# A change to a kernel

A Trainium2 kernel in raw Bass. Each change is traced through the code before it is run; then its result is given, and at the end why.

## The inputs

From the reference program:

~~~python
kernel_name = 'mk_xattn_ffn_d1_seqx_r8_af38a8'
~~~

The reference program's inputs, by name, type and shape:

~~~text
x: float32 [16, 256, 128]
ctx_1024: float32 [16, 1601, 128]
L0_xattn_q_w: float32 [128, 128]
L0_xattn_q_b: float32 [128]
L0_xattn_k_w: float32 [128, 128]
L0_xattn_k_b: float32 [128]
L0_xattn_v_w: float32 [128, 128]
L0_xattn_v_b: float32 [128]
L0_xattn_o_w: float32 [128, 128]
L0_xattn_o_b: float32 [128]
L0_ffn_router_w: float32 [8, 128]
L0_ffn_w1: float32 [8, 128, 512]
L0_ffn_w2: float32 [8, 512, 128]
~~~

## The kernel

This version passes the check below. Parts that the changes do not touch are left out, as marked.

~~~python
from contextlib import ExitStack
import numpy as np
import concourse.bass as bass
from concourse import mybir
F32 = mybir.dt.float32
F32R = mybir.dt.float32r
BF16 = mybir.dt.bfloat16
I32 = mybir.dt.int32
U32 = mybir.dt.uint32
ALU = mybir.AluOpType
ACT = mybir.ActivationFunctionType
AX = mybir.AxisListType.X
P = 128
BATCHES = 16
TOKENS = 256
CONTEXT = 1601
DIM = 128
HEADS = 16
HD = DIM // HEADS
BLOCK = 64
TILES = TOKENS // P
GROUPS = HEADS // 4
UNITS = GROUPS * TILES
EXPERTS = 8
HIDDEN = 512
# ... lines 26 to 33 stand in the diff
MASKED = -1e30
FAR = float(1 << 20)
# ... lines 36 to 39 left out
CONST_ROWS = P - FLAG_ROW
MASK_ROW = 64
# ... lines 42 to 48 stand in the diff
EXPERT = P + 4 * TOKENS
LIMIT = EXPERT + 8
# ... lines 51 to 53 left out
WQ, WQR, WK, WKR, WV, WO, WR = (n * DIM for n in range(7))
WEIGHTS = WR + EXPERTS
# ... lines 56 to 61 stand in the diff
        return [(4 * c + t, t * P, min(P, CHUNKS[c] - t * P)) for t in range(-(-CHUNKS[c] // P))]
    def full_tiles(c):
        return [t for t in tiles_of(c) if t[2] == P]
    es = ExitStack()
    with es:
        def sb(name, shape, dt=F32):
            return es.enter_context(nc.sbuf_tensor(name, shape, dt))
        def two(name, shape, dt=F32):
            return [sb(f"{name}{n}", shape, dt) for n in range(2)]
        def sem(name):
            return es.enter_context(nc.semaphore(name))
        bank = [es.enter_context(nc.psum_tensor(f"bank{n}", [P, 512], F32)) for n in range(8)]
# ... lines 74 to 81 left out
        ident = cst[:, IDENT:IDENT + P]
# ... lines 83 to 106 left out
        probs = two("probs", [P, 512])
        csb = two("csb", [P, GROUPS, TOKENS])
        recip = two("recip", [P, HEADS])
        ctxn = sb("ctxn", [P, TILES, DIM])
        ctxT = sb("ctxT", [P, TOKENS])
        xres = two("xres", [P, TILES, DIM])
        x1 = two("x1", [P, TILES, DIM])
        stats2 = sb("stats2", [P, TILES, 6])
        mv2 = sb("mv2", [P, TILES, 2])
# ... lines 116 to 122 stand in the diff
        top_index = sb("top_index", [P, TILES, 8], U32)
        chosen = sb("chosen", [P, 2, TILES, EXPERTS])
        both16 = sb("both16", [P, TILES, EXPERTS], BF16)
        place = sb("place", [P, TILES, EXPERTS])
        over = sb("over", [P, TILES, EXPERTS])
        place2 = sb("place2", [P, TILES, EXPERTS])
# ... lines 129 to 138 stand in the diff
        number = sb("number", [P, 11])
        share = sb("share", [P, 11])
        total = two("total", [P, 11])
        w1raw = two("w1raw", [P, HIDDEN])
        w2raw = two("w2raw", [P, FC, DIM])
        w1p = two("w1p", [P, 2, HIDDEN], F32R)
# ... lines 145 to 172 stand in the diff
            n = per if n is None else n
            if isinstance(batch, int):
                if batch >= BATCHES:
                    batch, n = BATCHES - 1, per
                if batch * per + n <= 0:
                    return
            eng.wait_ge(S[name], batch * per + n)
        def after_same(eng, name, per, par, pair, ahead):
            n = pair + (par + ahead) // 2
            if not isinstance(n, int) or n >= 0:
                eng.wait_ge(S[f"{name}{(par + ahead) % 2}"], n * per + per)
# ... lines 184 to 186 left out
        def apart(eng, name):
            eng.sem_inc(S[name], 1)
        def on(batch):
            return not isinstance(batch, int) or 0 <= batch < BATCHES
        FIRST, LOOP, END, LAST = -4, 2, 10, 18
# ... lines 192 to 199 left out
        def experts(eng, body):
            for e in range(EXPERTS):
                body(e, e % 2)
        def chunk_done(eng, name, per, e, c, n=None):
            n = per if n is None else n
            v = (e * NCH + c) * per + n
            if isinstance(e, int) and v <= 0:
                return
# ... lines 208 to 214 stand in the diff
                if not on(j):
                    return
                after(sp, "xn1_s", 2, j - 2)
                apart(sp, "past_sp")
                after(sp, "stats1_s", 2, j - 1)
                apart(sp, "past_sp")
                sp.dma_start(xin[par][:], x[j, :, :].rearrange("(t p) c -> p t c", p=P)).then_inc(S["x_in"], 16)
            def load_context(j, par):
# ... lines 223 to 226 left out
                sp.dma_start(cin[par][:], ctx_in[j, 0:TOKENS, :].rearrange("(t p) c -> p t c", p=P)).then_inc(S["c_in"], 16)
            load_x(0, 0)
            load_context(0, 0)
            sp.dma_start(cst[:], consts).then_inc(S["consts_in"], 16)
            sp.dma_start(wts[:], weights).then_inc(S["consts_in"], 16)
            sp.dma_start(cbias[:], col_bias).then_inc(S["consts_in"], 16)
            sp.dma_start(rbias[:], row_bias.unsqueeze(0).to_broadcast([P, DIM])).then_inc(S["consts_in"], 16)
            sp.dma_start(cst16[:], consts16).then_inc(S["consts_in"], 16)
            sp.dma_start(mask_rows[MASK_ROW:P, 0, :], q_rows[MASK_ROW - FLAG_ROW:, :]).then_inc(S["masks_in"], 16)
            sp.dma_start(mask_rows[MASK_ROW:P, 1:3, :], k_rows[MASK_ROW - FLAG_ROW:, :, :]).then_inc(S["masks_in"], 16)
            load_x(1, 1)
            for n in range(2):
                sp.dma_start(scr_q[n, FLAG_ROW:MASK_ROW, :].rearrange("r (h t) -> r h t", h=HEADS),
                             q_rows[0:MASK_ROW - FLAG_ROW, :].unsqueeze(1).to_broadcast(
                                 [MASK_ROW - FLAG_ROW, HEADS, TOKENS])).then_inc(S["pack_rows_in"], 16)
                for v in range(2):
# ... lines 243 to 258 stand in the diff
                to = (scr_q, scr_k)[s][par, 0:FLAG_ROW, :].rearrange("(n d) (h t) -> (d h) n t", n=PAIRS, h=HEADS)
                if s == 0:
                    for quarter in range(4):
                        after(sp, f"packed{quarter}", 32, j - 2)
                        apart(sp, "past_sp")
                    after(sp, "part3", 1, j)
                    apart(sp, "past_sp")
                    for part, at, times in ((0, 0, 3), (1, 3, 2), (2, 5, 1)):
# ... lines 267 to 269 left out
                else:
                    for at, run in ((0, 3), (3, 2), (5, 1)):
                        sp.dma_start(to[:, at:at + run, :], parts[:, 0:run, 1, :]).then_inc(S["scr_w"], 16)
# ... lines 273 to 294 left out
            def body(k, par, pair):
                other = 1 - par
                if isinstance(k, int) and k == -2:
                    sp.wait_ge(S["pack_rows_in"], PACK_ROWS)
# ... lines 299 to 303 left out
                if not (isinstance(k, int) and k == FIRST):
                    if not (isinstance(k, int) and k == FIRST + 1):
                        load_context(k + 4, par)
# ... lines 307 to 316 stand in the diff
                    after(sp, "xr_in", 16, k - 1)
# ... lines 318 to 325 stand in the diff
                    return
                if not isinstance(e, int) or e >= 2:
                    sp.wait_ge(S["tags_s"], (e - 1) * 2)
                    apart(sp, "past_sp")
                chunk_done(sp, "xt2_mm", 1, e - 1, 0)
                apart(sp, "past_sp")
                start = e * QUEUE
                full = queues[bass.ds(start, 10 * P), :].rearrange("(p t) c -> p t c", t=10)
                if isinstance(e, int) and e == 0:
                    sp.dma_start(xs[par][:, 0:4, :], full[:, 0:4, :]).then_inc(S["xs_first"], 16)
                    sp.dma_start(xs[par][:, 4:10, :], full[:, 4:10, :]).then_inc(S["xs_rest"], 16)
                else:
                    sp.dma_start(xs[par][:, 0:10, :], full).then_inc(S["xs_in"], 16)
                sp.dma_start(xs[par][0:USED - 10 * P, 10, :],
                             queues[bass.ds(start + 10 * P, USED - 10 * P), :]
                             ).then_inc(S["xs_rest" if isinstance(e, int) and e == 0 else "xs_in"], 16)
            def load_weights(e, par):
                if isinstance(e, int) and e >= EXPERTS:
                    return
                if not isinstance(e, int) or e >= 2:
                    sp.wait_ge(S["w_lo"], (e - 1) * 2)
                    apart(sp, "past_sp")
                if not isinstance(e, int) or e >= 1:
                    sp.wait_ge(S["w_hi"], e * 2)
                    apart(sp, "past_sp")
                sp.dma_start(w1raw[par][:], w1[e, :, :]).then_inc(S["w_in"], 16)
                sp.dma_start(w2raw[par][:], w2[e, :, :].rearrange("(c f) h -> f c h", f=P)).then_inc(S["w_in"], 16)
            load_weights(0, 0)
            sp.wait_ge(S["xs_cleared"], 2)
# ... lines 355 to 373 stand in the diff
                return nc.tensor.matmul(o, l, r, start=start, stop=stop)
            ab, bb, cb = bank[0:2], bank[2:4], bank[4]
            m0, m1, m2 = bank[5:8]
            def readers(k, *waits):
                for name, per, batch, n in (waits if isinstance(k, int) else waits[-1:]):
# ... lines 379 to 396 left out
            def scores_by_query(j, par, u):
# ... lines 398 to 403 left out
                for hj in range(4):
                    for odd in range(2):
                        i, h = 2 * i2 + odd, 4 * hg + hj
                        ks = max(0, BLOCK * (i - 1))
                        last = mm(ab[u % 2][BLOCK * odd:BLOCK * odd + BLOCK, hj * P:(hj + 1) * P],
                                  q_pack[par][:, h, BLOCK * i:BLOCK * (i + 1)], k_pack[par][:, odd, h, ks:ks + P])
                last.then_inc(S["a_mm"], 1)
            def scores_by_key(j, par, u):
# ... lines 412 to 417 left out
                for hj in range(4):
                    for odd in range(2):
                        i, h = 2 * i2 + odd, 4 * hg + hj
                        ks = max(0, BLOCK * (i - 1))
                        last = mm(bb[u % 2][:, hj * P + odd * BLOCK:hj * P + (odd + 1) * BLOCK],
                                  k_pack[par][:, odd, h, ks:ks + P], q_pack[par][:, h, BLOCK * i:BLOCK * (i + 1)])
                last.then_inc(S["b_mm"], 1)
            def weigh_values(j, par, u):
# ... lines 426 to 433 left out
                for odd in range(2):
                    i = 2 * i2 + odd
                    for hj in range(4):
                        col = (hg % 2) * TOKENS + BLOCK * i
                        last = mm(cb[32 * hj:32 * hj + 32, col:col + BLOCK],
# ... lines 439 to 441 left out
            def values(k, par):
                j = k + 1
                if on(j):
                    m0_read(k, 0)
                    after(pe, "xct_s", 1, j)
                    for a in range(3):
                        last = mm(m0[:, a * P:(a + 1) * P], xcT[1 - par][:, TOKENS + BLOCK * a:TOKENS + BLOCK * a + P],
# ... lines 449 to 457 left out
            def inputs_across(k, par):
                j = k + 3
                if on(j):
# ... lines 461 to 465 left out
                    for t in range(TILES):
                        last = nc.tensor.transpose(m1[:, (2 + t) * P:(3 + t) * P], cin[1 - par][:, t, :], ident)
# ... lines 468 to 475 left out
            def context_across(k, par, t):
                j = k - 1
                if on(j):
                    (m0_read if t == 0 else m1_read)(k, 1 + t)
                    after(pe, "csb_s", 2, j)
                    for g in range(GROUPS):
                        last = nc.tensor.transpose((m0, m1)[t][:, g * P:(g + 1) * P],
                                                   csb[1 - par][:, g, t * P:(t + 1) * P], ident)
                    last.then_inc(S["ct_mm"], 1)
            def body(k, par, pair):
                if isinstance(k, int) and k == -1:
                    pe.wait_ge(S["obias_s"], 1)
                for u in range(UNITS):
# ... lines 489 to 500 left out
                    if u == 2:
                        if on(k - 2):
                            m2_read(k, 0)
                            after(pe, "xn2_s", 2, k - 2)
                            for t in range(TILES):
                                last = nc.tensor.transpose(m2[:, t * P:(t + 1) * P], rows[par][:, 0, t, 0:DIM], ident)
# ... lines 507 to 509 left out
                        if on(k - 2):
                            m2_read(k, 1)
                            for t in range(TILES):
                                last = mm(m2[:, t * EXPERTS:(t + 1) * EXPERTS], xn2T[:, t * P:(t + 1) * P],
# ... lines 514 to 520 left out
                    if u == 5:
                        if on(k - 1):
                            m1_read(k, 4)
                            after(pe, "norm_s", 2, k - 1)
                            for t in range(TILES):
                                last = nc.tensor.transpose(m1[:, t * P:(t + 1) * P], ctxn[:, t, :], ident)
# ... lines 527 to 535 left out
                    if u == 6 and on(k - 1):
# ... lines 537 to 541 left out
                        for t in range(TILES):
                            last = mm(m2[:, t * P:(t + 1) * P], ctxT[:, t * P:(t + 1) * P], wts[:, WO:WO + DIM], False, t == TILES - 1)
# ... lines 544 to 551 left out
            up, downs, xt, yt = bank[0:4], (bank[4], bank[7]), bank[5], bank[6]
            def rows_across(e, par, c):
# ... lines 554 to 565 left out
                for t, col, n in tiles_of(c):
                    last = nc.tensor.transpose(xt[:, col:col + n], xs[par][0:n, t, 0:DIM], ident[0:n, 0:n])
                last.then_inc(S["xt2_mm"], 1)
            def hidden(e, par, c, sp_):
                n = CHUNKS[c]
                chunk_done(pe, "xt_lo", 1, e, c)
                if c == 0:
                    pe.wait_ge(S["w_lo"], 2 * e + 2)
                for f in range(FC):
                    chunk_done(pe, "h_hi", FC, e, c - 1, f + 1)
                    for i, (a, b) in enumerate(((0, 0), (1, 0), (0, 1))):
                        last = mm(up[f][:, 0:n], w1p[par][:, a, f * P:(f + 1) * P], xTp[sp_][:, b, 0:n], i == 0, i == 2)
                    last.then_inc(S["up_mm"], 1)
            def out_of_hidden(e, par, c, sp_):
# ... lines 580 to 587 stand in the diff
                        last = mm(down[:, 0:n], w2p[par][:, a, f, :], hidp[sp_][:, b, f, 0:n],
                                  f == 0 and i == 0, f == FC - 1 and i == 2)
                last.then_inc(S["down_mm"], 1)
# ... lines 591 to 597 stand in the diff
                first = isinstance(e, int) and e == 0
# ... lines 599 to 605 stand in the diff
                    else:
                        rows_across(e + 1, 1 - par, 0)
                    if c >= 1:
# ... lines 609 to 617 stand in the diff
            pe.wait_ge(S["scattered0"], BATCHES // 2 * 2 * TILES * 16)
            for n in range(10):
                mm(up[3][:], wts[:, WO:WO + DIM], wts[:, 0:512])
            rows_across(0, 0, 0)
            experts(pe, body2)
# ... lines 623 to 638 stand in the diff
            m0, m1, m2 = bank[5:8]
# ... lines 640 to 645 left out
            def copy_sums(j, par, p):
# ... lines 647 to 650 left out
                nc.scalar.copy(csb[par][:, 2 * p:2 * p + 2, :].rearrange("p g t -> p (g t)"), cb[:]).then_inc(S["csb_s"], 1)
# ... lines 652 to 704 left out
            up, downs, xt = bank[0:4], (bank[4], bank[7]), bank[5]
            def split_rows(e, c, s):
# ... lines 707 to 710 left out
                nc.scalar.copy(xTp[s][:, 0, 0:CHUNKS[c]], xt[:, 0:CHUNKS[c]]).then_inc(S["xt_hi"], 1)
            def split_weights(e, par):
                if isinstance(e, int) and e >= EXPERTS:
                    return
                act.wait_ge(S["w_in"], 32 * e + 32)
                chunk_done(act, "down_mm", 1, e - 2, NCH - 1)
                nc.scalar.copy(w1p[par][:, 0, :], w1raw[par][:]).then_inc(S["w_hi"], 1)
                nc.scalar.copy(w2p[par][:, 0, :, :], w2raw[par][:]).then_inc(S["w_hi"], 1)
# ... lines 719 to 728 stand in the diff
            split_rows(0, 0, 0)
            def body2(e, par):
                first = isinstance(e, int) and e == 0
                for c in range(NCH):
                    s = (par * NCH + c) % 2
                    for f in range(FC):
                        if f == 2:
                            if c < NCH - 1:
# ... lines 737 to 756 left out
        def _(dve):
# ... lines 758 to 807 left out
            def norm2(k, par, n):
# ... lines 809 to 823 left out
                else:
                    after(dve, "mv2_s", 2, j)
                    after(dve, "rstd2_s", 1, j - 1)
                    v.tensor_scalar(var2[:], mv2[:, :, 1], EPS, None, ALU.add).then_inc(S["var2_s"], 1)
            def normalise_result(k, par, pair, t):
                j = k - 2
                if not on(j):
                    return
# ... lines 832 to 838 stand in the diff
                j = k - 2
                if not on(j):
                    return
                dve.wait_ge(S["tags_set"], 6)
# ... lines 843 to 849 stand in the diff
                    return
                sums = [m[:].rearrange("p (h c) -> p h c", c=32) for m in (m0, m1)]
                for t in range(TILES):
# ... lines 853 to 855 left out
                    v.reciprocal(recip[t][:], sums[t][:, :, HD]).then_inc(S["rec_s"], 1)
# ... lines 857 to 871 left out
            def route(k, par, n):
# ... lines 873 to 875 left out
                def done(ins):
                    ins.then_inc(S["router"], 1)
# ... lines 878 to 894 left out
                    v.tensor_tensor(diff[:], top[:, :, 1], top[:, :, 0], ALU.subtract).then_inc(S["top_s"], 1)
# ... lines 896 to 903 left out
                    v.tensor_tensor(both16[:], chosen[:, 0, :, :], chosen[:, 1, :, :], ALU.add).then_inc(S["both_s"], 1)
# ... lines 905 to 913 left out
                    v.tensor_tensor(count[:], count[:], m0[:, 16:24], ALU.add).then_inc(S["ranked"], 1)
# ... lines 915 to 926 left out
                        v.tensor_tensor(index[par][:], sums[:], nowhere[par][:], ALU.min).then_inc(S["gate_s"], 1)
# ... lines 928 to 935 left out
                v.tensor_tensor(rbias[:], rbias[:], cb[:, 0:DIM], ALU.add).then_inc(S["obias_s"], 1)
# ... lines 937 to 940 left out
                    v.tensor_copy(rbias16[:, 0, :], rbias[:]).then_inc(S["bias_s"], 1)
                    dve.wait_ge(S["bias_s"], 1)
                    v.tensor_tensor(rbias_rest[:, 0, :], rbias[:], rbias16[:, 0, :], ALU.subtract).then_inc(S["bias_s"], 1)
                    dve.wait_ge(S["bias_s"], 2)
                    v.tensor_copy(rbias16[:, 1, :], rbias_rest[:, 0, :]).then_inc(S["bias_s"], 1)
# ... lines 946 to 1006 left out
            xt, yt = bank[5], bank[6]
# ... lines 1008 to 1013 left out
            def rest_of_weights(e, par):
# ... lines 1015 to 1019 left out
                v.tensor_tensor(w2p[par][:, 1, :, :], w2raw[par][:], w2p[par][:, 0, :, :].bitcast(F32), ALU.subtract
                                ).then_inc(S["w_lo"], 1)
            def tags(e, par):
                if isinstance(e, int) and e == 0:
                    dve.wait_ge(S["xs_first"], 16)
                    dve.wait_ge(S["xs_rest"], 32)
                else:
                    dve.wait_ge(S["xs_in"], e * 32)
                if not isinstance(e, int) or e > 0:
                    added_all(dve, e - 1)
                apart(dve, "past_dve")
                weight, tag = xs[par][:, :, DIM], xs[par][:, :, DIM + 1]
                def done(ins):
                    ins.then_inc(S["vacant_s"], 1)
                done(v.tensor_scalar(total[0][:], weight, 1.0, None, ALU.add))
# ... lines 1035 to 1092 stand in the diff
                first = isinstance(e, int) and e == 0
                for c in range(NCH):
                    s = (par * NCH + c) % 2
                    for f in range(FC):
                        if f == 2:
                            if c < NCH - 1:
# ... lines 1099 to 1134 stand in the diff
            def scale_of_input(j):
                if on(j):
                    after(pool, "var1_s", 1, j)
                    after(pool, "xn1_s", 2, j - 1)
# ... lines 1139 to 1145 stand in the diff
                after(pool, "tok_s", 1, j)
# ... lines 1147 to 1156 stand in the diff
                for n in range(2):
                    g.memset(xs[n][:, 10, :], 0.0).then_inc(S["xs_cleared"], 1)
                pool.wait_ge(S["v_ones"], 2)
                for n in range(2):
                    g.memset(v_sb[n][:, :, :, HD:2 * HD], 1.0).then_inc(S["v_ones"], 1)
                pool.wait_ge(S["consts_in"], CONST_LOADS)
                g.tensor_copy(count[:], cst[:, START:START + 8]).then_inc(S["counted"], 1)
                for n in range(2):
                    for choice in range(2):
                        g.tensor_scalar(nowhere[n][:, choice * TILES:(choice + 1) * TILES], cst[:, TOK:TOK + TILES], 2.0,
                                        float(EXPERTS * QUEUE + 2 * TOKENS * n + choice), ALU.mult, ALU.add
                                        ).then_inc(S["counted"], 1)
# ... lines 1169 to 1175 left out
            def body(k, par, pair):
# ... lines 1177 to 1179 left out
                if on(k + 3):
# ... lines 1181 to 1184 left out
                    g.tensor_tensor(qk[:], straight[:], turned[:], ALU.add).then_inc(S["qk_s"], 1)
                    after(pool, "part1", 1, k + 3)
                    after(pool, "part2", 1, k + 2)
                    g.tensor_tensor(rest[:], qk[:], parts[:, 0, :, :], ALU.subtract).then_inc(S["rest_s"], 1)
# ... lines 1189 to 1225 stand in the diff
    c[:, IDENT:IDENT + P] = np.eye(P, dtype=f)
    half = HD // 2
# ... lines 1228 to 1256 left out
def kernel(x, ctx_1024, L0_xattn_q_w, L0_xattn_q_b, L0_xattn_k_w, L0_xattn_k_b, L0_xattn_v_w, L0_xattn_v_b,
# ... lines 1258 to 1279 left out
    ins = [nc.dram_tensor(n, a.shape, mybir.dt.from_np(a.dtype), kind="ExternalInput").ap() for n, a in arrays.items()]
# ... lines 1281 to 1284 left out
~~~

## The check

Each version is built for the chip and then run in the instruction-level simulator with its race detector on. The run must end, and the outputs must be finite and agree with the reference within bounds. A version can fail by a data race, a semaphore race, a deadlock, NaN or inf, wrong values, a read of memory that it has not written, or a refusal by the build. The simulator fills memory that was never written with NaN and refuses most reads of bytes that still belong to an earlier tile. The race detector takes semaphore waits and drains, with what follows from them, as order. Queue order serves between TensorE's matmuls and transposes, except in the row-tile case below; on another engine it does not order a compute instruction's write after an earlier compute instruction's read, whatever the distance. It also counts as data races, when nothing orders them, two engines on one PSUM bank and 32-partition quadrant, reads included; two matmuls from different row tiles of one tiling mode into one bank and quadrant; and two Pool instructions in which different Q7 cores both read or both write the same 16 partitions, the cores being counted from each operand's start partition. A wait on an engine's compute instruction covers its earlier compute instructions. Most reads of SBUF or PSUM bytes last written under another tensor's name are refused, padding included.

## Change 1, to the kernel above

~~~diff
--- before.py
+++ after.py
@@ -26,8 +26,9 @@
 ALL = BATCHES * TOKENS
 CAPACITY = int(1.25 * ALL * 2 / EXPERTS) + 1
 QUEUE = 1344
-INIT_P = 64
-INIT_R = QUEUE // INIT_P
+INIT_R = 16
+BLOCKS = 5
+CLEARED_IN = {-1: (0,), 0: (1, 2), 1: (3, 4)}
 USED = 1284
 ROW = DIM + 2
 EPS = 1e-5
@@ -42,7 +43,8 @@
 KEY_TILE = [0, 0, 1, 2]
 BIAS_ROWS = 96
 TAIL = USED - CAPACITY + 1
-LEFT = EXPERTS * TAIL
+PLACES = 2 * ALL
+PIECE = 2
 CHUNKS = [512, 512, USED - 1024]
 FC = HIDDEN // P
 IDENT, COSQ, SINQ, COSK, SINK = 0, P, P + TOKENS, P + 2 * TOKENS, P + 3 * TOKENS
@@ -56,6 +58,7 @@
 def build(nc, x, ctx_in, weights, col_bias, row_bias, consts, consts16, q_rows, k_rows, w1, w2, out):
     scr_q = nc.dram_tensor("q_scratch", [2, MASK_ROW, HEADS * TOKENS], BF16).ap()
     scr_k = nc.dram_tensor("k_scratch", [2, FLAG_ROW, HEADS * TOKENS], BF16).ap()
+    results = nc.dram_tensor("results", [PLACES + QUEUE, DIM], F32).ap()
     queues = nc.dram_tensor("queues", [EXPERTS * QUEUE + 4 * TOKENS, ROW], F32).ap()
     NCH = len(CHUNKS)
     def tiles_of(c):
@@ -116,7 +119,7 @@
         var2 = sb("var2", [P, TILES])
         rstd2 = sb("rstd2", [P, TILES])
         rows = two("rows", [P, 2, TILES, ROW])
-        base = two("base", [P, TILES, DIM])
+        base = sb("base", [P, BATCHES, TILES, DIM])
         xn2T = sb("xn2T", [P, TOKENS])
         top = sb("top", [P, TILES, 8])
         diff = sb("diff", [P, TILES])
@@ -129,10 +132,12 @@
         picked = sb("picked", [P, 2, TILES, EXPERTS])
         index = two("index", [P, 2 * TILES], I32)
         mask_rows = sb("mask_rows", [P, 3, TOKENS], BF16)
-        empty = sb("empty", [INIT_P, INIT_R, ROW])
+        empty = sb("empty", [P, INIT_R, ROW])
         xs = two("xs", [P, 11, ROW])
         row_gate = two("row_gate", [P, 11])
         row_token = two("row_token", [P, 11], I32)
+        second = sb("second", [P, 11])
+        doubled = sb("doubled", [P, 11])
         spare_i = sb("spare_i", [P, 11], I32)
         spare = sb("spare", [P, 11])
         vacant = sb("vacant", [P, 11])
@@ -145,28 +150,24 @@
         w2p = two("w2p", [P, 2, FC, DIM], F32R)
         xTp = two("xTp", [P, 2, 512], F32R)
         yT = two("yT", [P, 512])
-        ys = [sb(f"ys{c}", [P, len(full_tiles(c)), DIM]) for c in range(NCH)]
+        ys = [sb(f"ys{c}", [P, len(tiles_of(c)), DIM]) for c in range(NCH)]
         with ExitStack() as packs:
             def pack_buffers(name, shape):
                 return [packs.enter_context(nc.sbuf_tensor(f"{name}{n}", shape, BF16)) for n in range(2)]
             q_pack = pack_buffers("q_pack", [P, HEADS, TOKENS])
             k_pack = pack_buffers("k_pack", [P, 2, HEADS, TOKENS])
-        left = sb("left", [LEFT, 2])
-        left_work = sb("left_work", [LEFT, 12])
-        left_index = sb("left_index", [LEFT, 1], I32)
-        left_same = sb("left_same", [LEFT, LEFT])
-        left_yT = sb("left_yT", [P, LEFT])
-        left_ys = sb("left_ys", [LEFT, 2, DIM])
-        hid = two("hid", [P, FC, 512])
-        hidp = two("hidp", [P, 2, FC, 512], F32R)
+        with ExitStack() as hiddens:
+            hid = [hiddens.enter_context(nc.sbuf_tensor(f"hid{n}", [P, FC, 512], F32)) for n in range(2)]
+            hidp = [hiddens.enter_context(nc.sbuf_tensor(f"hidp{n}", [P, 2, FC, 512], F32R)) for n in range(2)]
+        pairs = [sb(f"pairs{n}", [P, PIECE * TILES, 2, DIM]) for n in range(BATCHES // PIECE)]
         S = {}
-        for name in """consts_in masks_in pack_rows_in masks_made vbias_mm obias_s x_in c_in bias_s bias_made init_made spare_made init_out dump_out v_ones counted half_set
+        for name in """consts_in masks_in pack_rows_in masks_made vbias_mm obias_s x_in c_in bias_s bias_made init_made spare_made init_out v_ones counted half_set
             stats1_s mv1_s var1_s rstd1_s xn1_s xt_mm xct_s q_mm k_mm roped_q roped_k qk_s part1 rest_s part2 part3
             scr_w packed0 packed1 packed2 packed3 a_mm max_s mparts mt_mm mt_s m_packed0 m_packed1 v_mm v_s b_mm prob_s pv_mm csb_s
             ct_mm rec_s norm_s ctxt_mm ctxt_s y_mm xr_in x1_s stats2_s mv2_s var2_s rstd2_s xn2_s
-            tags_set rowcopy_s base_s tok_s base_out0 base_out1 xn2t_mm xn2t_s logit_mm top_s exp_gate gate_s both_s prefix_mm ranked
+            tags_set rowcopy_s base_s tok_s xn2t_mm xn2t_s logit_mm top_s exp_gate gate_s both_s prefix_mm ranked
             router indexed xs_cleared past_dve past_pool past_sp scattered0 scattered1
-            xs_first xs_rest xs_in vacant_s tags_s left_in left_set left_kept left_mm left_weighed left_ready left_added w_in w_hi w_lo xt2_mm xt_hi xt_lo up_mm silu_s h_hi h_lo down_mm yt_s yt_mm ys_s added0 added1 added2""".split():
+            xs_first xs_rest xs_in vacant_s tags_s pairs_in pair_sum summed out_written results_clear w_in w_hi w_lo xt2_mm xt_hi xt_lo up_mm silu_s h_hi h_lo down_mm yt_s yt_mm ys_s ys4_s added0 added1 added2""".split():
             S[name] = sem(name)
         block = es.enter_context(nc.Block())
         def after(eng, name, per, batch, n=None):
@@ -208,7 +209,7 @@
             eng.wait_ge(S[name], v)
         def added_all(eng, e):
             for c in range(NCH):
-                eng.wait_ge(S[f"added{c}"], e * (16 * len(full_tiles(c))))
+                eng.wait_ge(S[f"added{c}"], e * (16 * len(tiles_of(c))))
         @block.sync
         def _(sp):
             def load_x(j, par):
@@ -243,16 +244,7 @@
                     sp.dma_start(k_pack[n][FLAG_ROW:MASK_ROW, v, :, :],
                                  k_rows[0:MASK_ROW - FLAG_ROW, v, :].unsqueeze(1).to_broadcast(
                                      [MASK_ROW - FLAG_ROW, HEADS, TOKENS])).then_inc(S["pack_rows_in"], 16)
-            def empty_queues(first, last):
-                for e in range(first, last):
-                    sp.dma_start(queues[e * QUEUE:(e + 1) * QUEUE, :].rearrange("(p r) c -> p r c", p=INIT_P),
-                                 empty[:]).then_inc(S["init_out"], 16)
             load_context(1, 1)
-            sp.wait_ge(S["init_made"], 1)
-            sp.dma_start(out[ALL:ALL + QUEUE, :].rearrange("(p r) c -> p r c", p=INIT_P),
-                         empty[:, :, 0:DIM]).then_inc(S["dump_out"], 16)
-            empty_queues(0, 2)
-            REST_OF_QUEUES = [(2, 4), (4, 6), (6, 7), (7, 8)]
             def parts_out(j, par, s):
                 if not on(j):
                     return
@@ -307,10 +299,6 @@
                     load_x(k + 5, other)
                 maxima(k + 1, other, 0)
                 pack(k + 2, par, 1)
-                if on(k - 2):
-                    after(sp, "base_s", 1, k - 2)
-                    sp.dma_start(out[bass.ds((k - 2) * TOKENS, TOKENS), :].rearrange("(t p) c -> p t c", p=P),
-                                 base[par][:]).then_inc(S[f"base_out{par}"], 16)
                 if on(k):
                     after(sp, "x1_s", 1, k - 2)
                     apart(sp, "past_sp")
@@ -318,8 +306,6 @@
                     apart(sp, "past_sp")
                     sp.dma_start(xres[par][:], x[k, :, :].rearrange("(t p) c -> p t c", p=P)).then_inc(S["xr_in"], 16)
                 pack(k + 2, par, 2)
-                if isinstance(k, int) and -2 <= k < LOOP:
-                    empty_queues(*REST_OF_QUEUES[k + 2])
             steps(sp, body)
             def load_expert(e, par):
                 if isinstance(e, int) and e >= EXPERTS:
@@ -355,19 +341,24 @@
             for n in range(2):
                 sp.wait_ge(S[f"scattered{n}"], BATCHES // 2 * 2 * TILES * 16)
             load_expert(0, 0)
-            for e in range(EXPERTS):
-                sp.dma_start(left[TAIL * e:TAIL * (e + 1), :], queues[e * QUEUE + 10 * P:e * QUEUE + USED, DIM:DIM + 2]
-                             ).then_inc(S["left_in"], 16)
             def body2(e, par):
                 load_weights(e + 1, 1 - par)
                 load_expert(e + 1, 1 - par)
             experts(sp, body2)
-            sp.wait_ge(S["init_out"], 16 * EXPERTS)
-            sp.wait_ge(S["dump_out"], 16)
-            for n in range(2):
-                sp.wait_ge(S[f"base_out{n}"], 16 * BATCHES // 2)
+            sp.wait_ge(S["init_out"], 16 * (BLOCKS + 1))
             added_all(sp, EXPERTS)
-            sp.wait_ge(S["left_added"], 16)
+            pieces = BATCHES // PIECE
+            for n in range(pieces):
+                at = n * PIECE * TOKENS
+                sp.dma_start(pairs[n].rearrange("p t s c -> p t (s c)"),
+                             results[2 * at:2 * (at + PIECE * TOKENS), :].rearrange("(t p s) c -> p t (s c)", p=P, s=2)
+                             ).then_inc(S["pairs_in"], 16)
+            for n in range(pieces):
+                at = n * PIECE * TOKENS
+                sp.wait_ge(S["summed"], n + 1)
+                sp.dma_start(out[at:at + PIECE * TOKENS, :].rearrange("(t p) c -> p t c", p=P), pairs[n][:, :, 0, :]
+                             ).then_inc(S["out_written"], 16)
+            sp.wait_ge(S["out_written"], 16 * pieces)
         @block.tensor
         def _(pe):
             def mm(o, l, r, start=True, stop=True):
@@ -580,8 +571,6 @@
                 n = CHUNKS[c]
                 down = downs[sp_]
                 chunk_done(pe, "yt_s", 1, e, c - 2)
-                if c == 1 and e > 0:
-                    pe.wait_ge(S["left_kept"], e)
                 for f in range(FC):
                     chunk_done(pe, "h_lo", FC, e, c, f + 1)
                     for i, (a, b) in enumerate(((0, 0), (1, 0), (0, 1))):
@@ -591,7 +580,9 @@
             def results_across(e, c, sp_):
                 chunk_done(pe, "yt_s", 1, e, c)
                 chunk_done(pe, "ys_s", 1, e, c - 1)
-                for t, col, n in full_tiles(c):
+                if c == 0 and e > 0:
+                    pe.wait_ge(S["ys4_s"], e)
+                for t, col, n in tiles_of(c):
                     last = nc.tensor.transpose(yt[0:n, (col // P) * DIM:(col // P + 1) * DIM], yT[sp_][:, col:col + n], ident)
                 last.then_inc(S["yt_mm"], 1)
             def body2(e, par):
@@ -599,7 +590,7 @@
                 for c in range(NCH):
                     s = (e_par(par) + c) % 2
                     hidden(e, par, c, s)
-                    if first and c == 2:
+                    if c == 2:
                         results_across(e, 0, s)
                     if c < NCH - 1:
                         rows_across(e, par, c + 1)
@@ -609,9 +600,7 @@
                         out_of_hidden(e, par, c - 1, 1 - s)
                     elif not first:
                         out_of_hidden(e - 1, 1 - par, NCH - 1, 1 - s)
-                    if c >= 2 and not first:
-                        results_across(e, c - 2, s)
-                    elif not first:
+                    if c < 2 and not first:
                         results_across(e - 1, c + 1, s)
             def e_par(par):
                 return par * NCH
@@ -623,16 +612,8 @@
             e = EXPERTS - 1
             s = (NCH * EXPERTS - 1) % 2
             out_of_hidden(e, e % 2, NCH - 1, s)
-            chunk_done(pe, "h_hi", FC, e, NCH - 1)
-            pe.wait_ge(S["left_set"], 1)
-            mm(up[0][0:LEFT, 0:LEFT], left_work[:, 0:1].to_broadcast([LEFT, LEFT]), ident[0:LEFT, 0:LEFT]
-               ).then_inc(S["left_mm"], 1)
             results_across(e, NCH - 2, 1 - s)
             results_across(e, NCH - 1, s)
-            pe.wait_ge(S["left_kept"], EXPERTS)
-            nc.tensor.transpose(up[1][0:LEFT, 0:DIM], left_yT[:], ident).then_inc(S["left_mm"], 1)
-            pe.wait_ge(S["left_weighed"], 1)
-            mm(up[2][0:LEFT, 0:DIM], left_same[:], left_ys[:, 0, :]).then_inc(S["left_mm"], 1)
         @block.scalar
         def _(act):
             bb, cb = bank[2:4], bank[4]
@@ -719,10 +700,8 @@
             def copy_results(e, c, s):
                 chunk_done(act, "down_mm", 1, e, c)
                 chunk_done(act, "yt_mm", 1, e, c - 2)
-                n = P * len(full_tiles(c))
+                n = CHUNKS[c]
                 nc.scalar.copy(yT[s][:, 0:n], downs[s][:, 0:n]).then_inc(S["yt_s"], 1)
-                if c == NCH - 1:
-                    nc.scalar.copy(left_yT[:, TAIL * e:TAIL * (e + 1)], downs[s][:, n:n + TAIL]).then_inc(S["left_kept"], 1)
             act.wait_ge(S["half_set"], 1)
             nc.scalar.activation(unused[:], half_neg[:], ACT.Silu)
             split_weights(0, 0)
@@ -832,7 +811,6 @@
                 if t == 0:
                     after(dve, "rstd2_s", 1, j)
                     after_same(dve, "scattered", 64, par, pair, -4)
-                    after_same(dve, "base_out", 16, par, pair, -4)
                 v.tensor_scalar(rows[par][:, 0, t, 0:DIM], x1[par][:, t, :], mv2[:, t, 0:1], rstd2[:, t:t + 1],
                                 ALU.subtract, ALU.mult).then_inc(S["xn2_s"], 1)
             def base_and_tags(k, par):
@@ -843,7 +821,8 @@
                 v.tensor_tensor(rows[par][:, :, :, DIM + 1], rows[par][:, :, :, DIM + 1], tag_step[:], ALU.add
                                 ).then_inc(S["tok_s"], 1)
                 after(dve, "xn2_s", 2, j)
-                v.tensor_tensor(base[par][:], x1[par][:], rows[par][:, 0, :, 0:DIM], ALU.add).then_inc(S["base_s"], 1)
+                here = base[:, j, :, :] if isinstance(j, int) else base[:, bass.ds(j, 1), :, :].rearrange("p b t c -> p (b t) c")
+                v.tensor_tensor(here, x1[par][:], rows[par][:, 0, :, 0:DIM], ALU.add).then_inc(S["base_s"], 1)
             def context(k):
                 j = k - 1
                 if not on(j):
@@ -1035,58 +1014,34 @@
                 done(v.scalar_tensor_tensor(vacant[:], tag, 0.0, spare[:], ALU.is_equal, ALU.mult))
                 done(v.scalar_tensor_tensor(number[:], tag, -1.0, tag, ALU.mult, ALU.max))
                 done(v.scalar_tensor_tensor(share[:], tag, 0.0, weight, ALU.is_ge, ALU.max))
-                dve.wait_ge(S["vacant_s"], e * 5 + 1)
+                done(v.tensor_scalar(second[:], tag, 0.0, -2.0, ALU.is_lt, ALU.add))
+                dve.wait_ge(S["vacant_s"], e * 7 + 1)
                 apart(dve, "past_dve")
                 done(v.reciprocal(total[1][:], total[0][:]))
-                dve.wait_ge(S["vacant_s"], e * 5 + 4)
+                dve.wait_ge(S["vacant_s"], e * 7 + 5)
                 apart(dve, "past_dve")
-                v.scalar_tensor_tensor(row_token[par][:], number[:], -1.0, vacant[:], ALU.add, ALU.add
-                                       ).then_inc(S["tags_s"], 1)
-                dve.wait_ge(S["vacant_s"], e * 5 + 5)
+                done(v.scalar_tensor_tensor(doubled[:], number[:], 2.0, vacant[:], ALU.mult, ALU.add))
+                dve.wait_ge(S["vacant_s"], e * 7 + 6)
                 apart(dve, "past_dve")
                 v.tensor_tensor(row_gate[par][:], share[:], total[1][:], ALU.mult).then_inc(S["tags_s"], 1)
+                dve.wait_ge(S["vacant_s"], e * 7 + 7)
+                apart(dve, "past_dve")
+                v.tensor_tensor(row_token[par][:], doubled[:], second[:], ALU.add).then_inc(S["tags_s"], 1)
             def weigh_results(e, par, c, s):
                 chunk_done(dve, "yt_mm", 1, e, c)
                 if isinstance(e, int) or c == 0:
                     dve.wait_ge(S["tags_s"], 2 * e + 2)
                 if not isinstance(e, int) or e >= 1:
-                    dve.wait_ge(S[f"added{c}"], e * (16 * len(full_tiles(c))))
+                    dve.wait_ge(S[f"added{c}"], e * (16 * len(tiles_of(c))))
+                for t, col, n in tiles_of(c):
+                    if n < P:
+                        v.tensor_scalar(ys[c][0:n, col // P, :], yt[0:n, col:col + DIM], row_gate[par][0:n, t:t + 1],
+                                        None, ALU.mult).then_inc(S["ys4_s"], 1)
                 full = full_tiles(c)
                 t0, m = full[0][0], len(full)
                 v.tensor_tensor(ys[c][:, 0:m, :], yt[:, 0:m * DIM].rearrange("p (t c) -> p t c", c=DIM),
                                 row_gate[par][:, t0:t0 + m].unsqueeze(2).to_broadcast([P, m, DIM]), ALU.mult
                                 ).then_inc(S["ys_s"], 1)
-            number_l, total_l, recip_l, share_l, gate_l, none_l, twice_l, far_l = (
-                left_work[:, n:n + 1] for n in range(8))
-            def step(ins, n):
-                ins.then_inc(S["left_set"], 1)
-                dve.wait_ge(S["left_set"], n)
-                apart(dve, "past_dve")
-            def left_tags():
-                dve.wait_ge(S["left_in"], 16 * EXPERTS)
-                weight, tag = left[:, 0:1], left[:, 1:2]
-                step(v.scalar_tensor_tensor(number_l, tag, -1.0, tag, ALU.mult, ALU.max), 1)
-                step(v.tensor_scalar(total_l, weight, 1.0, None, ALU.add), 2)
-                step(v.reciprocal(recip_l, total_l), 3)
-                step(v.scalar_tensor_tensor(share_l, tag, 0.0, weight, ALU.is_ge, ALU.max), 4)
-                step(v.tensor_tensor(gate_l, share_l, recip_l, ALU.mult), 5)
-                step(v.tensor_scalar(none_l, tag, 0.0, FAR, ALU.is_equal, ALU.mult), 6)
-            def left_results():
-                dve.wait_ge(S["left_mm"], 1)
-                step(v.tensor_scalar(left_same[:], up0[0:LEFT, 0:LEFT], number_l, None, ALU.is_equal), 7)
-                with nc.allow_low_precision(reason="counts of rows"):
-                    step(v.reduce_sum(twice_l, left_same[:], AX), 8)
-                step(v.tensor_scalar(twice_l, twice_l, 1.5, FAR, ALU.is_ge, ALU.mult), 9)
-                step(v.scalar_tensor_tensor(far_l, left[:, 1:2], 0.0, twice_l, ALU.is_lt, ALU.mult), 10)
-                step(v.tensor_tensor(far_l, far_l, none_l, ALU.max), 11)
-                step(v.scalar_tensor_tensor(far_l, number_l, -1.0, far_l, ALU.add, ALU.add), 12)
-                step(v.tensor_tensor(left_index[:], far_l, spare[0:LEFT, 0:1], ALU.min), 13)
-                dve.wait_ge(S["left_mm"], 2)
-                v.tensor_tensor(left_ys[:, 0, :], up1[0:LEFT, 0:DIM], gate_l.to_broadcast([LEFT, DIM]), ALU.mult
-                                ).then_inc(S["left_weighed"], 1)
-                dve.wait_ge(S["left_mm"], 3)
-                v.tensor_copy(left_ys[:, 1, :], up2[0:LEFT, 0:DIM]).then_inc(S["left_ready"], 1)
-            up0, up1, up2 = bank[0:3]
             rest_of_weights(0, 0)
             rest_of_rows(0, 0, 0)
             def body2(e, par):
@@ -1099,36 +1054,39 @@
                                 rest_of_rows(e, c + 1, 1 - s)
                             else:
                                 rest_of_rows(e + 1, 0, 1 - s)
-                        if f == 3 and first and c == 2:
+                        if f == 3 and c == 2:
                             weigh_results(e, par, 0, s)
                         chunk_done(dve, "silu_s", FC, e, c, f + 1)
                         chunk_done(dve, "h_hi", FC, e, c, f + 1)
                         v.tensor_tensor(hidp[s][:, 1, f, 0:CHUNKS[c]], hid[s][:, f, 0:CHUNKS[c]],
                                         hidp[s][:, 0, f, 0:CHUNKS[c]].bitcast(F32), ALU.subtract
                                         ).then_inc(S["h_lo"], 1)
-                    if c >= 2 and not first:
-                        weigh_results(e, par, c - 2, s)
-                    elif not first:
+                    if c < 2 and not first:
                         weigh_results(e - 1, 1 - par, c + 1, s)
                     if c == 0:
                         rest_of_weights(e + 1, 1 - par)
                     if c == 1:
                         tags(e, par)
-                    if first and c == 2:
-                        left_tags()
             dve.wait_ge(S["spare_made"], 2)
             experts(dve, body2)
             e = EXPERTS - 1
             s = (NCH * EXPERTS - 1) % 2
             weigh_results(e, e % 2, NCH - 2, 1 - s)
             weigh_results(e, e % 2, NCH - 1, s)
-            left_results()
+            for n in range(BATCHES // PIECE):
+                dve.wait_ge(S["pairs_in"], 16 * n + 16)
+                v.tensor_tensor(pairs[n][:, :, 0, :], pairs[n][:, :, 0, :], pairs[n][:, :, 1, :], ALU.add
+                                ).then_inc(S["pair_sum"], 1)
+                dve.wait_ge(S["pair_sum"], n + 1)
+                v.tensor_tensor(pairs[n][:, :, 0, :], pairs[n][:, :, 0, :],
+                                base[:, PIECE * n:PIECE * (n + 1), :, :].rearrange("p b t c -> p (b t) c"), ALU.add
+                                ).then_inc(S["summed"], 1)
         @block.gpsimd
         def _(pool):
             g = nc.gpsimd
             g.memset(half_neg[:], -0.5).then_inc(S["half_set"], 1)
             g.memset(empty[:], 0.0).then_inc(S["init_made"], 1)
-            g.iota(spare_i[:], pattern=[[1, 11]], base=ALL + 1, channel_multiplier=10).then_inc(S["spare_made"], 1)
+            g.iota(spare_i[:], pattern=[[1, 11]], base=PLACES + 2, channel_multiplier=10).then_inc(S["spare_made"], 1)
             pool.wait_ge(S["spare_made"], 1)
             g.tensor_copy(spare[:], spare_i[:]).then_inc(S["spare_made"], 1)
             pool.wait_ge(S["half_set"], 1)
@@ -1139,7 +1097,7 @@
                     g.tensor_tensor(rstd1[:], var1[:], half_neg[:], ALU.pow).then_inc(S["rstd1_s"], 1)
             def rows_out(k, par):
                 j = k - 2
-                pool.wait_ge(S["init_out"], 16 * EXPERTS)
+                pool.wait_ge(S["init_out"], 16 * (BLOCKS + 1))
                 after(pool, "gate_s", 1, j)
                 after(pool, "exp_gate", 1, j)
                 after(pool, "rowcopy_s", 1, j)
@@ -1147,10 +1105,18 @@
                 apart(pool, "past_pool")
                 for n in range(2 * TILES):
                     g.indirect_dma_start(queues, bass.IndirectOffsetOnAxis(ap=index[par][:, n:n + 1], axis=0),
-                                         rows[par][:, n // TILES, n % TILES, :], None, compute_op=ALU.add
-                                         ).then_inc(S[f"scattered{par}"], 16)
+                                         rows[par][:, n // TILES, n % TILES, :], None).then_inc(S[f"scattered{par}"], 16)
                     if n == 2:
                         scale_of_input(k + 5)
+            def clear(block):
+                if block == 0:
+                    pool.wait_ge(S["init_made"], 1)
+                    tails = queues[0:EXPERTS * QUEUE, :].rearrange("(e r) c -> e r c", e=EXPERTS)[:, 10 * P:USED, :]
+                    g.dma_start(tails, empty[0:EXPERTS, 0:USED - 10 * P, :]).then_inc(S["init_out"], 16)
+                for_all = queues[0:EXPERTS * QUEUE, :].rearrange("(e r) c -> e r c", e=EXPERTS)
+                part = for_all[:, block * 16 * INIT_R:(block + 1) * 16 * INIT_R, :]
+                g.dma_start(part.rearrange("e (p r) c -> e p (r c)", p=16), empty[:].rearrange("q r c -> q (r c)")
+                            ).then_inc(S["init_out"], 16)
             def start():
                 for n in range(2):
                     g.memset(v_sb[n][:], 0.0).then_inc(S["v_ones"], 1)
@@ -1189,37 +1155,39 @@
                 if on(k + 3):
                     after(pool, "part2", 1, k + 3)
                     g.tensor_tensor(parts[:, 2, :, :], rest[:], parts[:, 1, :, :], ALU.subtract).then_inc(S["part3"], 1)
+                if isinstance(k, int) and k in CLEARED_IN:
+                    for block in CLEARED_IN[k]:
+                        clear(block)
                 if on(k - 1):
                     after(pool, "var2_s", 1, k - 1)
                     after(pool, "xn2_s", 2, k - 2)
                     g.tensor_tensor(rstd2[:], var2[:], half_neg[:], ALU.pow).then_inc(S["rstd2_s"], 1)
+                if not isinstance(k, int) or LOOP <= k < END:
+                    places = PLACES // (END - LOOP)
+                    g.dma_start(results[bass.ds((k - LOOP) * places, places), :].rearrange("(p r) c -> p (r c)", p=P),
+                                empty[:].rearrange("q r c -> q (r c)")[:, 0:places // P * DIM]
+                                ).then_inc(S["results_clear"], 16)
                 if on(k - 2):
                     rows_out(k, par)
                 else:
                     scale_of_input(k + 5)
             steps(pool, body)
-            for n in range(2):
-                pool.wait_ge(S[f"base_out{n}"], 16 * BATCHES // 2)
-            pool.wait_ge(S["dump_out"], 16)
+            pool.wait_ge(S["results_clear"], 16 * (END - LOOP))
             def body2(e, par):
                 for c in range(NCH):
                     s = (par * NCH + c) % 2
                     chunk_done(pool, "ys_s", 1, e, c)
                     if c == 0:
                         pool.wait_ge(S["tags_s"], 2 * e + 2)
-                    if c == 0 and (not isinstance(e, int) or e > 0):
-                        added_all(pool, e)
+                    if c == NCH - 1:
+                        pool.wait_ge(S["ys4_s"], e + 1)
                     apart(pool, "past_pool")
-                    for t, col, n in full_tiles(c):
-                        g.indirect_dma_start(out, bass.IndirectOffsetOnAxis(
+                    for t, col, n in tiles_of(c):
+                        g.indirect_dma_start(results, bass.IndirectOffsetOnAxis(
                             ap=row_token[par][0:n, t:t + 1], axis=0),
-                            ys[c][0:n, col // P, :], None, compute_op=ALU.add).then_inc(S[f"added{c}"], 16)
+                            ys[c][0:n, col // P, :], None).then_inc(S[f"added{c}"], 16)
             experts(pool, body2)
             added_all(pool, EXPERTS)
-            pool.wait_ge(S["left_ready"], 1)
-            g.indirect_dma_start(out, bass.IndirectOffsetOnAxis(ap=left_index[:, 0:1], axis=0),
-                                 left_ys[:, 1, :], None, compute_op=ALU.add).then_inc(S["left_added"], 16)
-            pool.wait_ge(S["left_added"], 16)
 def shape_constants():
     f = np.float32
     c = np.zeros((P, CONSTS), f)
~~~

### Trace

1. Inventory, in diff order.
- Constants: `INIT_R` = 16, `BLOCKS`, `CLEARED_IN`, `PLACES` = 8192, `PIECE` = 2.
- DRAM `results` [9536, 128] replaces accumulation into `out`.
- SBUF: `base` holds 16 batches, `empty` is [128,16,130], `second` and `doubled` are new, and `ys` gains a tail tile. The `left*` tensors go. `hid`/`hidp` are scoped, with eight `pairs` after them.
- Semaphores: `pairs_in`, `pair_sum`, `summed`, `out_written`, `results_clear` and `ys4_s` are new. `base_out*`, `dump_out` and `left_*` go.
- SP: queue clearing and base stores go; a final load/store of `pairs` is added.
- PE: the tail transpose joins `results_across`, whose placement changes. ACT: `copy_results` copies all 260 columns.
- DVE: `base`, `tags`, `weigh_results` and the final sums change.
- Pool: clears, plain scatters instead of adds, no `added_all(pool, e)`.

2. Space. `base` grows by 16384 − 2048 = 14336 B per partition, `ys` by 512, `second`/`doubled` by 88. `empty` shrinks from 10920 to 8320, and the left tensors give back about 1.3 KiB. Net growth is about 11 KiB. `hid`+`hidp` are 16+32 = 48 KiB, equal to the packs. `pairs` is 8 × 4096 = 32 KiB inside that. The total cannot be formed from the printed lines.

3. Queue clearing. Block b clears rows 256b..256b+255 of each expert; five blocks give 1280 rows, and the tail DMA covers 1280..1283, up to `USED`. There are six increments of 16, matching `16 * (BLOCKS + 1)`. They are issued at k = -1, 0, 1; the first `rows_out` is k = 2. Block 0 waits `init_made`. The block source is [128, 2080] and the destination [8, 16, 2080]: equal counts, different shapes. The printed lines do not show whether the builder objects, so no fault is counted.

4. Result clearing. k = 2..9 gives eight DMAs of 1024 rows, 8 rows × 128 = 1024 elements per partition, within 2080. Pool waits for the total of 128 before any result scatter. Rows from 8192 up are never cleared and never read: `pairs` ends at 2·4096 = 8192.

5. Indices. For a taken row `number` = token+1, and `second` is -1 for a negative tag, -2 otherwise, so the place is 2·token or 2·token+1. A vacant row gets 8194 + 10p + t − 2 = 8192 + 10p + t, at most 9472, in bounds. Can vacant rows of two experts collide unordered? The same slot has the same t, hence the same chunk. `weigh_results` waits `added{c}` for all earlier experts before writing `ys[c]`, and Pool waits the matching `ys_s`. Tile 10 names dump rows 10, 20, 30, 40, which tile 0 would use only if slots 10..40 were vacant, that is for an expert with very few tokens. The average is 1024, so this is not expected.

6. `tags` counts. The seven increments are total, vacant, number, share, second, reciprocal, doubled. Waits +1, +5, +6, +7 precede the matching readers. Expert e rewrites `second` and `doubled` after `weigh_results(e-1, .., 1, ..)` has waited `tags_s` ≥ 2e, which covers their last read. `row_token[par]` is rewritten after `added_all(dve, e - 1)`, covering the scatters of e−2.

7. Tail tile. `tiles_of(2)` is (8,0,128), (9,128,128), (10,256,4). `yT` now holds columns 0..259; the output is `yt[0:4, 256:384]`, inside one bank. DVE writes `ys[2][0:4, 2, :]`, incrementing `ys4_s` once per expert. The next PE use of `yt` waits both `ys_s` ≥ 3e and `ys4_s` ≥ e, and Pool waits `ys4_s` ≥ e+1. `added` totals are 64, 64, 48 per expert, consistent in every wait.

8. Deadlock question for the moved `results_across(e, 0, s)`. At c = 2 it needs `yt_s(e,0)`, from the down product issued at c = 1, and `ys_s` of (e−1, 2), which DVE produces at the end of c = 1. DVE's `weigh_results(e, .., 0, ..)` at f = 3 needs only that transpose, and PE's preceding `hidden(e, .., 2)` needs no later `h_lo`. The printed lines form no cycle; ACT's copy positions are left out.

9. Removed waits. SP's `after(sp, "base_s", ...)` stood before the `xres` load and so ordered the read of `x1[par]` before its rewrite. For batch k the residual needs `y_mm`, which follows `norm_s`, a DVE instruction issued after that base operation. A wait on an engine's compute instruction covers its earlier compute instructions, so the order remains. Final reads of `base` are covered by the chain `ys_s` → `added` → `pairs_in`, provided `pairs_in` is sound.

10. `pairs` over `hid`/`hidp`. SP issues the loads after `added_all(sp, EXPERTS)`. That follows the last `ys_s`, `yt_mm`, `yt_s` and `down_mm`, so old readers are done. Each load fills its whole piece, so new names are written before use if the load has landed.

11. Does DVE's wait prove that? SP runs `for n in range(pieces)` with eight `dma_start(...).then_inc(S["pairs_in"], 16)` and no wait between them. DVE runs `dve.wait_ge(S["pairs_in"], 16 * n + 16)`. At n = 0 the threshold is 16 while up to 128 increments are in flight. The Trainium skill's DMA page says two DMAs in flight on one semaphore can satisfy an intermediate threshold through the later one's early engines, and that completion is not FIFO per issuing engine. With load 0 at 15 and load 1 at 1, the semaphore reads 16 and piece 0 is incomplete. Waits 32 through 112 have the same defect; only 128 is the full sum.

12. Does a line separate the loads? `summed` is waited only in SP's second loop, after all eight issues. Elsewhere this kernel closes such gaps: `load_x` waits `stats1_s` of the previous batch, `load_weights` waits `w_hi`, and expert 0 uses separate `xs_first` and `xs_rest`. No such line exists here.

13. The remaining semaphores. `out_written` is waited at its total of 128. `pair_sum` and `summed` are raised by DVE in order. `added{c}` of expert e starts only after the earlier total is met, so it is unambiguous.

14. Weighing. The layout, counts and scatters hold on the printed lines. The `pairs_in` waits for pieces 0..6 can be met by different increments whatever the inputs. The same gap leaves DVE's read of `pairs[n]` unproven, but the ambiguous wait is met first. The expected failure is a semaphore race; the unformed space total and the clear's unequal shapes are lesser risks.

Verdict before the run: it fails with a semaphore race (chance of passing: 8 in 100).

### Result

The version failed with a semaphore race.

~~~text
SemaphoreRace: DVE (I-8482) waits for semaphore $189 pairs_in >= 16, which can be met by SP (I-787) (incremented it to 16) and also by SP (I-794) (incremented it to 128): on hardware the wait may pass after either.
~~~

## Trying a fix

Step 11 found this fault: DVE's `pairs_in` >= 16 is the wait for piece 0, while SP's I-787 and I-794 are among eight unseparated loads, raising $189 to 16 and 128. One semaphore per piece makes every wait a full total and keeps the piecewise overlap.

~~~diff
--- before.py
+++ after.py
@@ -168,5 +168,5 @@
             tags_set rowcopy_s base_s tok_s xn2t_mm xn2t_s logit_mm top_s exp_gate gate_s both_s prefix_mm ranked
             router indexed xs_cleared past_dve past_pool past_sp scattered0 scattered1
-            xs_first xs_rest xs_in vacant_s tags_s pairs_in pair_sum summed out_written results_clear w_in w_hi w_lo xt2_mm xt_hi xt_lo up_mm silu_s h_hi h_lo down_mm yt_s yt_mm ys_s ys4_s added0 added1 added2""".split():
+            xs_first xs_rest xs_in vacant_s tags_s pairs_in0 pairs_in1 pairs_in2 pairs_in3 pairs_in4 pairs_in5 pairs_in6 pairs_in7 pair_sum summed out_written results_clear w_in w_hi w_lo xt2_mm xt_hi xt_lo up_mm silu_s h_hi h_lo down_mm yt_s yt_mm ys_s ys4_s added0 added1 added2""".split():
             S[name] = sem(name)
         block = es.enter_context(nc.Block())
@@ -353,5 +353,5 @@
                 sp.dma_start(pairs[n].rearrange("p t s c -> p t (s c)"),
                              results[2 * at:2 * (at + PIECE * TOKENS), :].rearrange("(t p s) c -> p t (s c)", p=P, s=2)
-                             ).then_inc(S["pairs_in"], 16)
+                             ).then_inc(S[f"pairs_in{n}"], 16)
             for n in range(pieces):
                 at = n * PIECE * TOKENS
@@ -1075,5 +1075,5 @@
             weigh_results(e, e % 2, NCH - 1, s)
             for n in range(BATCHES // PIECE):
-                dve.wait_ge(S["pairs_in"], 16 * n + 16)
+                dve.wait_ge(S[f"pairs_in{n}"], 16)
                 v.tensor_tensor(pairs[n][:, :, 0, :], pairs[n][:, :, 0, :], pairs[n][:, :, 1, :], ALU.add
                                 ).then_inc(S["pair_sum"], 1)
~~~

Each of the eight semaphores is raised by one load only, so 16 can be reached in one way and proves that its own piece has landed. The patch needs seven more semaphores; $189 with 21 later names leaves room below 256 if numbering follows the list. The remaining risk is a data race that the first message hid, perhaps around `x1` or the reused `hid` bytes; the printed waits appear to cover both. Chance of passing: 80 in 100.

The patched version passed the check.

The pass confirms that one semaphore per load removes the refused wait and that no further fault shows in the check; the patched version was not run on a chip. This cures the fault and costs only seven more semaphores; DVE still waits for each piece separately. The forecast's "21 later names" is wrong: 22 names follow in the printed list. Its numbering remark assumed list order. No other printed place needs the same mend.

## Why change 1 failed

The deciding rule is in the Trainium skill's DMA page: DMAs in flight that share a semaphore can fill an intermediate threshold through a later DMA's early engines, so it asks for one semaphore per in-flight slot. Before the change nothing needed protecting here, since results were accumulated into `out` and no `pairs` were loaded. On a chip DVE could add bytes that have not landed; the failing version was not run on one.

The trace in hindsight. The trace's forecast was right, by the real cause. Step 11 decided it, and step 12 confirmed that no wait separates the loads.

Step 8's "needs only that transpose" is too narrow: `weigh_results` also waits for `tags_s` and `added0`. The first is raised by DVE's own earlier `tags(e, par)` and the second by the scatters of expert e−1, so step 8's finding stands.

Step 2's space total, step 3's unequal DMA shapes, step 8's ACT order and step 9's `y_mm` and `norm_s` chain could not be settled from the printed lines. The patched version keeps all four unchanged, so the build accepts the space and the shapes, and the check finds no deadlock and no race on `x1`. Step 5's judgement that dump rows 10 to 40 do not collide rested on the average load of 1024. The check found no race there with the inputs of that run; other inputs are not run.

To carry over. When a change issues several DMAs on one semaphore with no wait between them, check each wait against the total in flight. A threshold below that total proves no particular DMA complete. For a DMA that is consumed separately, give it its own semaphore, or issue the next DMA on that semaphore only after a wait has shown that the earlier increments are all in; a wait for the total in flight serves too.
